# A change to a kernel

A Trainium2 kernel in raw Bass for eight cores. Each change is traced through the code before it is run; then its result is given, and at the end why.

## The inputs

From the reference program:

~~~python
kernel_name = 'mk_prb_d1_jaxref_1024_7db675'
def setup_inputs(seed: int = 0):
    np.random.seed(seed)
    _w = jnp.asarray
    def _L0_attn_setup():
        import jax, jax.numpy as jnp
        import numpy as np
        D_MODEL = 1024
        N_HEADS = 16
        D_LATENT = 256
        HEAD_DIM = D_MODEL // N_HEADS
        def apply_rope(x):
            B, T, H, D = x.shape
            inv_freq = 1.0 / 10000.0 ** (jnp.arange(0, D, 2, dtype=jnp.float32) / D)
            t = jnp.arange(T, dtype=jnp.float32)
            freqs = t[:, None] * inv_freq[None, :]
            sin_f = jnp.sin(freqs)[None, :, None, :]
            cos_f = jnp.cos(freqs)[None, :, None, :]
            x1, x2 = jnp.split(x, 2, axis=-1)
            return jnp.concatenate([x1 * cos_f - x2 * sin_f, x1 * sin_f + x2 * cos_f], axis=-1)
        key = jax.random.key(seed)
        ks = jax.random.split(key, 10)
        B, T = (4, 4096)
        s = lambda fan_in: 1.0 / np.sqrt(fan_in)
        return {'x': jax.random.normal(ks[0], (B, T, D_MODEL), dtype=jnp.float32), 'Wq': jax.random.normal(ks[1], (D_MODEL, D_MODEL), dtype=jnp.float32) * s(D_MODEL), 'bq': jnp.zeros((D_MODEL,), jnp.float32), 'Wdown': jax.random.normal(ks[2], (D_MODEL, D_LATENT), dtype=jnp.float32) * s(D_MODEL), 'bdown': jnp.zeros((D_LATENT,), jnp.float32), 'Wup': jax.random.normal(ks[3], (D_LATENT, 2 * D_MODEL), dtype=jnp.float32) * s(D_LATENT), 'bup': jnp.zeros((2 * D_MODEL,), jnp.float32), 'Wout': jax.random.normal(ks[4], (D_MODEL, D_MODEL), dtype=jnp.float32) * s(D_MODEL), 'bout': jnp.zeros((D_MODEL,), jnp.float32)}
    _L0_attn_in = _L0_attn_setup()
    def _L0_ffn_setup():
        import jax, jax.numpy as jnp
        import numpy as np
        B, S, H, E = (2, 8192, 1024, 8)
        SCALE = 0.5
        key = jax.random.key(seed)
        k1, k2 = jax.random.split(key)
        x = jax.random.normal(k1, (B, S, H), dtype=jnp.float32)
        gate_w = jax.random.normal(k2, (E, H), dtype=jnp.float32) * 0.02
        coeff = SCALE * (1.0 + 0.05 * jnp.arange(E, dtype=jnp.float32))
        expert_w = coeff[:, None, None] * jnp.eye(H, dtype=jnp.float32)
        return {'x': x, 'gate_w': gate_w, 'expert_w': expert_w}
    _L0_ffn_in = _L0_ffn_setup()
    _d = {
        "L0_attn_x": _L0_attn_in["x"],
        "L0_attn_Wq": _L0_attn_in["Wq"],
        "L0_attn_bq": _L0_attn_in["bq"],
        "L0_attn_Wdown": _L0_attn_in["Wdown"],
        "L0_attn_bdown": _L0_attn_in["bdown"],
        "L0_attn_Wup": _L0_attn_in["Wup"],
        "L0_attn_bup": _L0_attn_in["bup"],
        "L0_attn_Wout": _L0_attn_in["Wout"],
        "L0_attn_bout": _L0_attn_in["bout"],
        "L0_ffn_gate_w": _L0_ffn_in["gate_w"],
        "L0_ffn_expert_w": _L0_ffn_in["expert_w"],
    }
    _x0 = _d["L0_attn_x"]
    _d["L0_attn_x"] = jax.random.normal(jax.random.fold_in(jax.random.key(seed), 1), (16, 4096, 1024), dtype=_x0.dtype)
    del _x0
    return _d
~~~

## The kernel

This version passes the check below. Parts that the changes do not touch are left out, as marked.

~~~python
import numpy as np
from contextlib import ExitStack
import concourse.bass as bass
import concourse.mybir as mybir
F32 = mybir.dt.float32
BF16 = mybir.dt.bfloat16
I32 = mybir.dt.int32
U32 = mybir.dt.uint32
AF = mybir.ActivationFunctionType
ALU = mybir.AluOpType
AX = mybir.AxisListType
D = 1024
TT = 256
BIG = float(2**30)
EPS = 1e-5
NOROW = 1000000.0
# ... lines 17 to 24 stand in the diff
        for name in ORDER:
            tile = k - 2 if name[0] == "W" else k
            if name[0] == "P":
# ... lines 28 to 32 left out
def build_core(NT):
    ntok = NT*TT
    NS = NT*2
    NB = NS + 7
    NQ = NT*4
    nc = bass.Bass("TRN2", target_bir_lowering=False)
    dram = lambda name, shape, dt, kind: nc.dram_tensor(name, shape, dt, kind=kind).ap()
# ... lines 40 to 49 left out
    ew_d = dram("ew", [8, D, D], F32, "ExternalInput")
    out_d = dram("out", [ntok, D], F32, "ExternalOutput")
    WeB_d = dram("WeB", [8, D, D], BF16, "Internal")
    WeT_d = dram("WeT", [8, 8, 128, D], BF16, "Internal")
# ... lines 54 to 57 left out
    E = ctx.enter_context
    sb = lambda name, shape, dt: E(nc.sbuf_tensor(name, shape, dt))
# ... lines 60 to 62 left out
    XN = [sb(f"XN{h}", [128, D], F32) for h in range(2)]
    HI = [sb(f"HI{h}", [128, D], BF16) for h in range(2)]
    LO = [sb(f"LO{h}", [128, D], BF16) for h in range(2)]
    iotaE = sb("iotaE", [128, 8], F32)
    iotaK = sb("iotaK", [128, NS], F32)
    iotaR = sb("iotaR", [128, 128], F32)
    iotaB = sb("iotaB", [128, NB], F32)
    tokv = sb("tokv", [128, NS], F32)
    itmp = sb("itmp", [128, 128], I32)
    Ltri = sb("Ltri", [128, 128], BF16)
    ones = sb("ones", [128, 128], BF16)
    m8 = sb("m8", [128, NS], F32)
    e8 = sb("e8", [128, NS], F32)
# ... lines 76 to 78 left out
    pos = sb("pos", [128, NS], F32)
    posi = sb("posi", [128, NS], I32)
    pbi = sb("pbi", [128, NS], I32)
    pbf = sb("pbf", [128, NS], F32)
    prf = sb("prf", [128, NS], F32)
    ebw = sb("ebw", [1, 8*NB], F32)
    ebf = sb("ebf", [1, NB], F32)
    ebi = sb("ebi", [1, NB], I32)
    tbl = sb("tbl", [128, NB], F32)
    tbn = sb("tbn", [128, NB], F32)
# ... lines 89 to 108 stand in the diff
    bqc = s1("bqc", [128, 8], F32)
    bkr = s1("bkr", [128, 8], F32)
    bk8 = s1("bk8", [128, 8], F32)
    bdc = s1("bdc", [128, 2], F32)
    BNS = s1("BNS", [128, 24], F32)
    MV = s1("MV", [128, 4], F32)
    RS = s1("RS", [128, 2], F32)
    LV = s1("LV", [128, 2], F32)
    warm = s1("warm", [128, 1], F32)
    NM = s1("NM", [128, 32], F32)
# ... lines 119 to 125 stand in the diff
    GW = Kx[1][0:8, 0:2048].bitcast(F32)
    GWh, GWl = Qx[1][0:8, 0:D], Qx[1][0:8, D:2*D]
    p1.close()
    WeS = [sb(f"WeS{kc}", [128, 8, D], BF16) for kc in range(8)]
    GTr = [sb(f"GTr{r}", [128, D], BF16) for r in range(3)]
    Gr = [HI[0], HI[1], LO[0], LO[1]] + [sb(f"Gr{r}", [128, D], BF16) for r in range(2)]
    Rr = [sb(f"Rr{r}", [128, D], F32) for r in range(NG)]
    ps = lambda name, shape, dt: E(nc.psum_tensor(name, shape, dt))
    SB = [ps(f"SB{r}", [128, 512], F32) for r in range(2)]
    AVB = ps("AVB", [128, 512], F32)
    DB = [ps(f"DB{r}", [128, 512], F32) for r in range(3)]
    PTB = ps("PTB", [128, 1024], BF16)
    TB = ps("TB", [128, 1024], BF16)
    U = unit_numbers(NT)
    sem = lambda name: E(nc.semaphore(name))
    s_c = sem("const_step"); s_id = sem("identity_done"); s_mk = sem("masks_done"); s_const = sem("const_done"); s_mkst = sem("mask_stored")
    s_wq = [sem(f"wq_loaded{j}") for j in range(4)]; s_wdn = sem("wdown_loaded"); s_wuk = sem("wupk_loaded"); s_wuv = sem("wupv_loaded")
    s_wo = sem("wout_loaded"); s_bias = sem("bias_loaded"); s_gf = sem("gate_loaded"); s_brow = sem("bout_rows_loaded"); s_bv = sem("v_bias_rows_loaded")
    s_bk8 = sem("bk8_done"); s_gt = sem("gate_split"); s_gtt = sem("gate_transposed"); s_gte = sem("gate_T_evacuated"); s_x = [sem(f"x_loaded{r}") for r in range(XR)]
    s_bn = sem("bn_done"); s_mv = sem("mean_var_done"); s_lv = sem("ln_var_done"); s_rs = sem("rstd_done"); s_xn = sem("xn_done"); s_xa = sem("x_plus_xn"); s_xs = sem("xsum_done")
    s_hi = sem("hi_done"); s_lo = sem("lo_done")
    s_his = [sem(f"hi_stored{h}") for h in range(2)]
    s_tt = sem("x_transposed"); s_tev = sem("xT_evacuated")
    s_dense = sem("dense_done"); s_df = [sem(f"dense_evacuated{b}") for b in range(3)]
    s_qmv = sem("q_odd_moved"); s_kmv = sem("k_odd_moved"); s_qmk = sem("q_mask_back"); s_kmk = sem("k_mask_back")
    s_vst = [sem(f"v_stored{h}") for h in range(2)]; s_v8 = [sem(f"v8_loaded{h}") for h in range(2)]
    s_smm = sem("scores_done"); s_max = sem("max_done"); s_sub = sem("max_subtracted"); s_exp = sem("exp_done")
    s_sum = sem("p_summed"); s_rd = sem("recip_done"); s_v0 = sem("v_zeros_done")
    s_scl = sem("p_scaled"); s_pt = sem("p_transposed"); s_ptev = sem("pT_evacuated")
    s_av = sem("av_done"); s_avev = sem("av_evacuated")
# ... lines 156 to 162 stand in the diff
    s_sc = [sem(f"rows_scattered{r}") for r in range(NG)]
    s_bt = sem("block_transposed"); s_btev = sem("block_T_evacuated"); s_bm = sem("block_mm"); s_badd = sem("block_added")
    block = E(nc.Block())
    def q_cols(b, grp):
# ... lines 167 to 177 stand in the diff
        g.memset(epsc[:, :], EPS)
        g.memset(Ltri[:, :], 1.0)
        g.iota(itmp[:, 0:128], pattern=[[1, 128]], base=0, channel_multiplier=0).then_inc(s_c, 1)
# ... lines 181 to 185 left out
        g.memset(ones[:, :], 1.0).then_inc(s_c, 1)
# ... lines 187 to 195 left out
        for kc in range(2):
            g.dma_start(WupK[:, kc*D:(kc+1)*D].rearrange("p (h d) -> p h d", d=64),
                        Wup_d.rearrange("(k p) (h u d) -> k p u h d", p=128, u=2, d=64)[kc, :, 0]).then_inc(s_wuk, 16)
        load_wq(2)
        load_wq(3)
        def lo(i, h):
            g.wait_ge(s_hi, 2*i + h + 1)
            if i:
                g.wait_ge(s_tt, 4*(i-1) + h + 3)
            g.tensor_tensor(LO[h][:, :], XN[h][:, :], HI[h][:, :], ALU.subtract).then_inc(s_lo, 1)
        def scale(n):
            g.wait_ge(s_rd, n + 1)
            p3 = Pb[n % 3][:, :].rearrange("p (g x) -> p g x", g=8)
            r3 = R4[:, (n % 4)*8:(n % 4)*8+8].unsqueeze(2).broadcast_to([128, 8, 64])
            g.tensor_tensor(p3, p3, r3, ALU.mult).then_inc(s_scl, 1)
        def x_sum(i, h):
            k = 2*i + h
            xs = X[i % XR][:, h*D:(h+1)*D]
            g.wait_ge(s_xn, k + 1)
            g.tensor_tensor(xs, xs, XN[h][:, :], ALU.add).then_inc(s_xa, 1)
            if k == 0:
# ... lines 217 to 222 stand in the diff
            for par in range(2):
                g.dma_start(WupV[:, kc*D+par*512:kc*D+par*512+512].rearrange("p (c d) -> p c d", d=64),
                            wup[kc, :, 1, par]).then_inc(s_wuv, 16)
# ... lines 226 to 230 left out
        g.dma_start(WoutS[:, :].rearrange("p (k f) -> p k f", k=8),
                    Wout_d.rearrange("(k p) f -> p k f", p=128)).then_inc(s_wo, 16)
        for h in range(2):
            x_sum(0, h)
        g.affine_select(out=Ltri[:, :], in_=Ltri[:, :], compare_op=ALU.is_gt, fill=0.0,
                        base=0, pattern=[[1, 128]], channel_multiplier=-1)
        g.tensor_copy(iotaR[:, :], itmp[:, 0:128])
        g.tensor_copy(iotaB[:, :], itmp[:, 0:NB])
        g.tensor_scalar(iotaK[:, :], itmp[:, 0:NS], 128.0, None, ALU.mult)
        g.tensor_scalar(iotaE[:, :], itmp[:, 0:8], -8.0, None, ALU.add).then_inc(s_c, 1)
        g.wait_ge(s_c, 3)
# ... lines 242 to 262 stand in the diff
                g.wait_ge(s_bt, j - NG + 1)
            g.indirect_dma_start(out=Gr[j % NG][:, :], out_offset=None, in_=xh_d,
                                 in_offset=bass.IndirectOffsetOnAxis(ap=idx[:, j:j+1], axis=0),
                                 bounds_check=bound, oob_is_err=False).then_inc(s_g[j % NG], 16)
        def gather_rows(j):
            if j >= NG:
                g.wait_ge(s_sc[j % NG], 16*(j//NG))
# ... lines 270 to 281 stand in the diff
            if i >= NT - XR:
                g.wait_ge(s_o1[i % XR], 32*(i//XR + 1))
        for j in range(NG - 2):
            gather_rows(j)
        for j in range(NB):
            if j + NG - 1 < NB:
                gather_hi(j + NG - 1)
            if j + NG - 2 < NB:
# ... lines 290 to 294 left out
        for r in range(NG):
            g.wait_ge(s_sc[r], 16*((NB - 1 - r)//NG + 1))
    @block.sync
    def sp(sy):
        def load_x(i):
            if i >= XR:
                sy.wait_ge(s_o1[i % XR], 32*(i//XR))
            sy.dma_start(X[i % XR][:, :].rearrange("p (h f) -> p h f", f=D),
                         x_d[i*TT:(i+1)*TT, :].rearrange("(h p) f -> p h f", p=128)).then_inc(s_x[i % XR], 16)
        def store_rows(i, h):
            u = U["W" + str(2*h + 1), i]
            sy.wait_ge(s_df[u % 3], u//3 + 1)
            u = U["W" + str(2*h), i]
            sy.wait_ge(s_df[u % 3], u//3 + 1)
            sy.dma_start(out_d[i*TT+h*128:i*TT+(h+1)*128, :],
                         X[i % XR][:, h*D:(h+1)*D]).then_inc(s_o1[i % XR], 16)
        def store_hi(i, h):
            sy.wait_ge(s_hi, 2*i + h + 1)
            sy.dma_start(xh_d[i*TT+h*128:i*TT+(h+1)*128, :], HI[h][:, :]).then_inc(s_his[h], 16)
        def transpose_we(m):
            e, c, r = m//8, m % 8, m % 4
            if m % 8 == 0:
                sy.wait_ge(s_web[e], 16)
            if m >= 4:
                sy.wait_ge(s_wst[r], 16*(m//4))
            sy.dma_start(WXS[r][:, :], WeB_d[e][:, c*128:(c+1)*128], transpose=True).then_inc(s_wx[r], 16)
        def store_we(m):
# ... lines 322 to 327 stand in the diff
        load_x(1)
        bv = bup_d.rearrange("(c o u d) -> u o c d", o=2, u=2, d=64)
        for par in range(2):
            sy.dma_start(bvB[:, par*512:par*512+512].rearrange("p (c d) -> p c d", d=64),
# ... lines 332 to 338 left out
        for r in range(2):
            sy.dma_start(Qx[r][64:68, 2048:4096], mk_d[0]).then_inc(s_mkst, 16)
            sy.dma_start(Kx[r][64:68, 2048:4096], mk_d[1]).then_inc(s_mkst, 16)
        done_x = 0
        for k in range(NT + 2):
# ... lines 344 to 350 stand in the diff
                    transpose_we(m)
# ... lines 352 to 362 stand in the diff
                for m in range(4*(k-3), 4*(k-3)+4):
                    transpose_we(m)
                    done_x = m + 1
            if k + 2 < NT:
                load_x(k + 2)
            if i < NT:
                b = i % 2
                for j in range(4):
                    u = U["Q" + str(j), i]
                    sy.wait_ge(s_df[u % 3], u//3 + 1)
# ... lines 373 to 378 stand in the diff
                    u = U["K" + str(j), i]
                    sy.wait_ge(s_df[u % 3], u//3 + 1)
                sy.dma_start(Kx[b][0:64, 2048:4096], Kx[b][64:128, 0:2048]).then_inc(s_kmv, 16)
                for h in range(2):
                    for j in range(2):
                        u = U["V" + str(2*h + j), i]
# ... lines 385 to 387 left out
                    sy.dma_start(v_d[b, h*128:(h+1)*128, :], VST[h][:, :]).then_inc(s_vst[h], 16)
                    if h == 0:
                        sy.wait_ge(s_kmv, 16*(i+1))
                        sy.dma_start(Kx[b][64:68, 0:2048], mk_d[1]).then_inc(s_kmk, 16)
                        if k + 1 < NT:
                            store_hi(k + 1, 1)
                    sy.wait_ge(s_vst[h], 16*(i+1))
                    if i >= 2:
                        sy.wait_ge(s_av, 4*(i-1))
                    for o in range(2):
# ... lines 398 to 411 stand in the diff
            if u >= 3:
                t.wait_ge(s_df[u % 3], u//3)
            return DB[u % 3]
        def transposes(i, j):
            h, low = TORD[j]//2, TORD[j] % 2
            if low:
# ... lines 418 to 422 left out
            src = LO[h] if low else HI[h]
            for c in range(8):
                last = t.transpose(TB[:, c*128:(c+1)*128], src[:, c*128:(c+1)*128], identb[:, :])
            last.then_inc(s_tt, 1)
        def q_unit(i, j):
            db = bank(U["Q" + str(j), i])
            if i == 0:
                t.wait_ge(s_wq[j], 16)
            for c in (2*j, 2*j + 1):
                for kc in range(8):
                    last = t.matmul(db[:, (c % 2)*TT:(c % 2)*TT+TT], WqS[:, kc*D+c*128:kc*D+(c+1)*128],
                                    xnT[i % 2][:, kc*TT:(kc+1)*TT], start=(kc == 0), stop=(kc == 7))
            last.then_inc(s_dense, 1)
        def lat_unit(i):
            db = bank(U["lat", i])
# ... lines 438 to 440 left out
            for c in range(2):
                for kc in range(8):
                    last = t.matmul(db[:, c*TT:(c+1)*TT], WdownS[:, kc*256+c*128:kc*256+(c+1)*128],
                                    xnT[i % 2][:, kc*TT:(kc+1)*TT], start=(kc == 0), stop=(kc == 7))
            last.then_inc(s_dense, 1)
        def gate_unit(i):
            db = bank(U["gate", i])
# ... lines 448 to 450 left out
            for h in range(2):
                for src, low in ((xnT[i % 2], 0), (loT, 1)):
                    for kc in range(8):
                        last = t.matmul(db[:, h*16:(h+1)*16], src[:, kc*TT+h*128:kc*TT+(h+1)*128],
                                        GT[:, kc*16:(kc+1)*16], start=(low == 0 and kc == 0), stop=(low == 1 and kc == 7))
            last.then_inc(s_dense, 1)
        def k_unit(i, j):
            db = bank(U["K" + str(j), i])
# ... lines 459 to 462 left out
            for c in (2*j, 2*j + 1):
                for kc in range(2):
                    last = t.matmul(db[:, (c % 2)*TT:(c % 2)*TT+TT], WupK[:, kc*D+c*128:kc*D+(c+1)*128],
                                    latT[:, kc*TT:(kc+1)*TT], start=(kc == 0), stop=(kc == 1))
            last.then_inc(s_dense, 1)
        def v_unit(i, j):
            db = bank(U["V" + str(j), i])
# ... lines 470 to 472 left out
            for kc in range(2):
                last = t.matmul(db[:, :], latT[:, kc*TT+h*128:kc*TT+(h+1)*128],
                                WupV[:, kc*D+par*512:kc*D+par*512+512], start=(kc == 0), stop=(kc == 1))
            last.then_inc(s_dense, 1)
        def w_unit(i, j):
            db = bank(U["W" + str(j), i])
# ... lines 479 to 482 left out
            for c in range(8):
                last = t.matmul(db[:, :], OST[i % 2][:, c*TT+h*128:c*TT+(h+1)*128],
                                WoutS[:, c*D+half*512:c*D+half*512+512], start=(c == 0), stop=(c == 7))
            last.then_inc(s_dense, 1)
        def scores(n):
# ... lines 488 to 495 left out
            for blk in range(4):
                for o in range(2):
                    for a2 in range(2):
                        grp = q*16 + blk*4 + a2*2 + o
                        last = t.matmul(SB[n % 2][a2*64:a2*64+64, blk*128+o*64:blk*128+o*64+64],
                                        q_cols(i % 2, grp), k_cols(i % 2, grp), start=True, stop=True)
            last.then_inc(s_smm, 1)
        def p_transposes(n):
            t.wait_ge(s_scl, n + 1)
# ... lines 505 to 508 left out
            for gg in range(4):
                last = t.transpose(PTB[:, gg*128:(gg+1)*128], Pb[n % 3][:, gg*128:(gg+1)*128], identb[:, :])
            last.then_inc(s_pt, 1)
        def av(n):
# ... lines 513 to 520 left out
            for blk in range(4):
                for a2 in range(2):
                    grp = q*8 + blk*2 + a2
                    for o in range(2):
                        v8 = V8[i % 2][o][:, grp*64:grp*64+64]
                        cols = blk*128 + a2*64 + o*32
                        for par in range(2):
                            last = t.matmul(AVB[par*64:par*64+64, cols:cols+32], v8,
# ... lines 529 to 539 stand in the diff
        t.wait_ge(s_gt, 2)
        for kc in range(8):
            for low, src in ((0, GWh), (1, GWl)):
                last = t.transpose(PTB[:, kc*16+low*8:kc*16+low*8+8], src[:, kc*128:(kc+1)*128], identb[0:8, 0:8])
        last.then_inc(s_gtt, 1)
        for k in range(NT + 2):
            p, w, nxt = k < NT, 0 <= k - 2 < NT, k + 1 < NT
            for s in range(8):
                n = 4*(k-1) + s//2
                if s % 2 == 0 and 0 <= n < NQ:
                    scores(n)
                if p and s == 0:
                    lat_unit(k)
                if p and s == 1:
                    q_unit(k, 1)
# ... lines 555 to 560 stand in the diff
                    v_unit(k, 1)
                if w and s == 4:
                    w_unit(k - 2, 0)
# ... lines 564 to 571 left out
                if s % 2 == 0 and 0 <= n - 1 < NQ:
                    p_transposes(n - 1)
                if s % 2 == 1 and 0 <= n - 1 < NQ:
# ... lines 575 to 583 left out
                    k_unit(k, 3)
                    v_unit(k, 0)
                if p and s == 5:
# ... lines 587 to 601 stand in the diff
            t.wait_ge(s_g[j % NG], 16*(j//NG + 1))
            if j >= 2:
                t.wait_ge(s_btev, j - 1)
            for c in range(8):
                last = t.transpose(TBS[j % 2][:, c*128:(c+1)*128], Gr[j % NG][:, c*128:(c+1)*128], identb[:, :])
            last.then_inc(s_bt, 1)
        t.wait_ge(s_idx, 1)
        t.wait_ge(s_ebi, 1)
        for u in (len(U) - 1, len(U) - 2, len(U) - 3):
# ... lines 611 to 618 left out
        for j in range(NB):
            reg = r_next
            e = t.snap(reg, donate=True, min_val=0, max_val=7)
            if j + 1 < NB:
# ... lines 623 to 625 left out
            if j < 8:
                t.wait_ge(s_we[j], 128)
# ... lines 628 to 631 left out
            for half in range(2):
                for kc in range(8):
                    w = WeS[kc][:, bass.ds(e, 1), half*512:half*512+512]
                    last = t.matmul(SETS[j % 3][half][:, :], GTr[j % 3][:, kc*128:(kc+1)*128], w,
                                    start=(kc == 0), stop=(kc == 7))
                    held.add(last.concise().split("R[")[1].split("]")[0])
                last.then_inc(s_bm, 1)
# ... lines 639 to 643 left out
    def act(a):
# ... lines 645 to 649 left out
        def rstd(i, h):
# ... lines 651 to 655 left out
            a.activation(RS[:, h:h+1], LV[:, h:h+1], AF.Exp, scale=-0.5).then_inc(s_rs, 1)
        def hi(i, h):
            a.wait_ge(s_xn, 2*i + h + 1)
            if i:
                a.wait_ge(s_tt, 4*(i-1) + h + 1)
                a.wait_ge(s_his[h], 16*i)
                a.wait_ge(s_lo, 2*(i-1) + h + 1)
            a.copy(HI[h][:, :], XN[h][:, :]).then_inc(s_hi, 1)
        def t_evac(i, j):
            h, low = TORD[j]//2, TORD[j] % 2
            a.wait_ge(s_tt, 4*i + j + 1)
            dst = loT if low else xnT[i % 2]
            a.copy(dst[:, :].rearrange("p (c x) -> p c x", x=TT)[:, :, h*128:(h+1)*128],
                   TB[:, :].rearrange("p (c x) -> p c x", x=128)).then_inc(s_tev, 1)
        def lat_evac(i):
            u = U["lat", i]
            a.wait_ge(s_dense, u + 1)
            if i == 0:
                a.wait_ge(s_bias, 64)
            for c in range(2):
                last = a.activation(latT[:, c*TT:(c+1)*TT], DB[u % 3][:, c*TT:(c+1)*TT], AF.Identity,
                                    bias=bdc[:, c:c+1])
            last.then_inc(s_df[u % 3], 1)
        def gate_evac(i):
            u = U["gate", i]
            a.wait_ge(s_dense, u + 1)
            a.copy(SC[:, 32*i:32*i+32], DB[u % 3][:, 0:32]).then_inc(s_df[u % 3], 1)
        def k_evac(i, j):
            u = U["K" + str(j), i]
            a.wait_ge(s_dense, u + 1)
            if i >= 2 and j == 0:
                a.wait_ge(s_smm, 4*(i-1))
# ... lines 688 to 690 left out
            for c in (2*j, 2*j + 1):
                last = a.activation(Kx[i % 2][:, c*TT:(c+1)*TT].rearrange("p (t g) -> p t g", t=4),
                                    DB[u % 3][:, (c % 2)*TT:(c % 2)*TT+TT].rearrange("p (g t) -> p t g", t=4),
                                    AF.Identity, bias=bk8[:, c:c+1], scale=0.125)
            last.then_inc(s_df[u % 3], 1)
        def av_evac(n):
            i, q = n//4, n % 4
            a.wait_ge(s_av, n + 1)
            if q == 0 and i >= 2:
                a.wait_ge(s_dense, U["W3", i-2] + 1)
# ... lines 701 to 708 left out
        def pt_evac(n):
            a.wait_ge(s_pt, n + 1)
            if n >= 2:
                a.wait_ge(s_av, n - 1)
# ... lines 713 to 723 left out
        for k in range(NT + 2):
            p = k < NT
            for s in range(8):
# ... lines 727 to 731 left out
                if s % 2 == 0 and 0 <= n < NQ:
# ... lines 733 to 735 left out
                if s % 2 == 0 and 0 <= n - 1 < NQ:
                    pt_evac(n - 1)
                if s % 2 == 1 and 0 <= n - 1 < NQ:
# ... lines 739 to 747 left out
                if k + 1 < NT and s in (2, 4):
                    hi(k + 1, s//2 - 1)
                if k + 1 < NT and s >= 4:
# ... lines 751 to 757 stand in the diff
                a.wait_ge(s_bm, 2*(j-2))
            a.copy(GTr[j % 3][:, :], TBS[j % 2][:, :]).then_inc(s_btev, 1)
    @block.vector
    def dve(v):
        def ln_stats(i, h):
            k = 2*i + h
            if h == 0:
                v.wait_ge(s_x[i % XR], 16*(i//XR + 1))
            xs = X[i % XR][:, h*D:(h+1)*D]
# ... lines 767 to 770 left out
        def ln_norm(i, h):
            k = 2*i + h
            xs = X[i % XR][:, h*D:(h+1)*D]
            v.wait_ge(s_rs, k + 1)
            if i:
                v.wait_ge(s_xa, 2*(i-1) + h + 1)
                v.wait_ge(s_hi, 2*(i-1) + h + 1)
                v.wait_ge(s_lo, 2*(i-1) + h + 1)
            v.tensor_scalar(XN[h][:, :], xs, MV[:, 2*h:2*h+1], RS[:, h:h+1],
                            ALU.subtract, ALU.mult).then_inc(s_xn, 1)
        def q_evac(i, j):
            u = U["Q" + str(j), i]
            v.wait_ge(s_dense, u + 1)
            if i >= 2 and j == 0:
                v.wait_ge(s_smm, 4*(i-1))
# ... lines 786 to 788 left out
            v.tensor_tensor(dst, src, bias, ALU.add).then_inc(s_df[u % 3], 1)
        def w_evac(i, j):
            u = U["W" + str(j), i]
            h, half = j//2, j % 2
            v.wait_ge(s_dense, u + 1)
            xs = X[i % XR][:, h*D+half*512:h*D+half*512+512]
            if j == 0:
                v.wait_ge(s_xs, 2*i + 2)
            v.tensor_tensor(xs, DB[u % 3][:, :], xs, ALU.add).then_inc(s_df[u % 3], 1)
        def row_max(n):
            v.wait_ge(s_smm, n + 1)
# ... lines 800 to 803 left out
            v.tensor_tensor(s3, s3, nm.unsqueeze(2).broadcast_to([128, 8, 64]), ALU.add).then_inc(s_sub, 1)
        def p_sum(n):
            v.wait_ge(s_exp, n + 1)
            if n >= 4:
                v.wait_ge(s_scl, n - 3)
            su = SU[:, (n % 4)*8:(n % 4)*8+8]
            v.tensor_reduce(su, Pb[n % 3][:, :].rearrange("p (g x) -> p g x", g=8), AX.X, ALU.add).then_inc(s_sum, 1)
            v.wait_ge(s_sum, n + 1)
            v.reciprocal(R4[:, (n % 4)*8:(n % 4)*8+8], su).then_inc(s_rd, 1)
        def v_evac(i, j):
            u = U["V" + str(j), i]
            h, par = j//2, j % 2
            v.wait_ge(s_dense, u + 1)
            if i and par == 0:
                v.wait_ge(s_vst[h], 16*i)
            if i == 0 and j == 0:
                v.wait_ge(s_bv, 32)
            v.tensor_tensor(VST[h][:, par*512:par*512+512], DB[u % 3][:, :], bvB[:, par*512:par*512+512],
                            ALU.add).then_inc(s_df[u % 3], 1)
        fA, fB = XN[0][:, 0:8*NS], XN[0][:, 512:512+8*NS]
        fC, fD = XN[1][:, 0:8*NS], XN[1][:, 512:512+8*NS]
        OH = HI[0][:, 0:8*NS]
        step = [0]
        def done(inst):
            inst.then_inc(s_so, 1)
            step[0] += 1
            v.wait_ge(s_so, step[0])
        def choose():
            u = U["gate", NT - 1]
# ... lines 833 to 838 stand in the diff
            se = lambda f: f.rearrange("p (s e) -> p s e", e=8)
            sc3 = SC[:, :].rearrange("p (s x) -> p s x", x=16)
            iE = iotaE[:, :].unsqueeze(1).broadcast_to([128, NS, 8])
            done(v.tensor_tensor(se(fA), sc3[:, :, 0:8], sc3[:, :, 8:16], ALU.add))
            done(v.tensor_reduce(m8[:, :], se(fA), AX.X, ALU.max))
            done(v.tensor_tensor(se(fB), se(fA), m8[:, :].unsqueeze(2).broadcast_to([128, NS, 8]), ALU.is_equal))
            done(v.tensor_tensor(se(fB), se(fB), iE, ALU.mult))
# ... lines 846 to 870 stand in the diff
            done(v.tensor_reduce(nb[:, :], es(b), AX.X, ALU.add))
            done(v.tensor_scalar(nb[:, :], nb[:, :], 1.0, None, ALU.max))
            done(v.tensor_copy(pfx[0][:, :], nb[:, :]))
            for r, k in enumerate((1, 2, 4)):
                src, dst = pfx[r % 2], pfx[(r + 1) % 2]
                v.tensor_copy(dst[:, 0:k], src[:, 0:k])
# ... lines 877 to 882 stand in the diff
            done(v.tensor_tensor(se(fB), se(fB), se(OH), ALU.mult))
            done(v.tensor_reduce(pos[:, :], se(fB), AX.X, ALU.add))
            done(v.tensor_copy(posi[:, :], pos[:, :]))
            done(v.tensor_scalar(pbi[:, :], posi[:, :], 7, None, ALU.logical_shift_right))
            done(v.tensor_copy(pbf[:, :], pbi[:, :]))
            done(v.scalar_tensor_tensor(prf[:, :], pbf[:, :], -128.0, pos[:, :], ALU.mult, ALU.add))
            eb3 = ebw[:, :].rearrange("p (j e) -> p j e", e=8)
            done(v.tensor_tensor(eb3, iotaB[0:1, :].unsqueeze(2).broadcast_to([1, NB, 8]),
# ... lines 891 to 909 stand in the diff
                v.memset(Gr[r][:, :], 0.0)
            v.memset(Gr[3][:, :], 0.0).then_inc(s_z, 1)
        for r in range(2):
            v.memset(V8[r][0][64:128, :], 0.0)
            last = v.memset(V8[r][1][0:64, :], 0.0)
        last.then_inc(s_v0, 1)
# ... lines 916 to 924 left out
        v.tensor_scalar(bk8[:, :], bkr[:, :], 0.125, None, ALU.mult).then_inc(s_bk8, 1)
        for k in range(NT + 2):
            p, w = k < NT, 0 <= k - 2 < NT
            for s in range(8):
                n = 4*(k-1) + s//2
                if s % 2 == 0 and 0 <= n < NQ:
# ... lines 931 to 936 stand in the diff
                    ln_norm(k + 1, s//2 - 1)
                if w and s in (5, 7):
                    w_evac(k - 2, s - 5)
                if s % 2 == 0 and 0 <= n < NQ:
                    p_sum(n)
                if p and s in (3, 5):
                    v_evac(k, s - 3)
                if k + 1 < NT and s in (1, 3):
# ... lines 945 to 959 stand in the diff
        for j in range(NB):
            v.wait_ge(s_r[j % NG], 16*(j//NG + 1))
            for half in range(2):
                v.wait_ge(s_bm, 2*j + half + 1)
                rs = Rr[j % NG][:, half*512:half*512+512]
                v.tensor_tensor(rs, SETS[j % 3][half][:, :], rs, ALU.add).then_inc(s_badd, 1)
# ... lines 966 to 998 left out
~~~

## The check

Each version is built for the chip and then run in the instruction-level simulator with its race detector on. The run must end, and the outputs must be finite and agree with the reference within bounds. A version can fail by a data race, a semaphore race, a deadlock, NaN or inf, wrong values, a read of memory that it has not written, or a refusal by the build. The simulator fills memory that was never written with NaN and refuses most reads of bytes that still belong to an earlier tile.

## Change 1, to the kernel above

~~~diff
--- before.py
+++ after.py
@@ -17,8 +17,8 @@
 XR = 5
 NG = 6
 TORD = (0, 2, 1, 3)
-ORDER = ("lat", "gate", "Q0", "Q1", "K0", "K1", "Q2", "K2", "Q3", "K3", "V0", "V1", "W0", "W1", "V2", "V3",
-         "W2", "W3", "PSP", "PST")
+ORDER = ("lat", "gate", "Q0", "Q1", "K0", "K1", "Q2", "K2", "PSP", "PST", "Q3", "K3", "V0", "V1", "W0", "W1",
+         "V2", "V3", "W2", "W3")
 def unit_numbers(NT):
     number = {}
     for k in range(NT + 2):
@@ -89,20 +89,27 @@
     idx = sb("idx", [128, NB], U32)
     p1 = ExitStack()
     s1 = lambda name, shape, dt: p1.enter_context(nc.sbuf_tensor(name, shape, dt))
+    xnT, Qx, Kx, V8 = [None]*2, [None]*2, [None]*2, [None]*2
+    LA, LB = (NT - 2) % 2, (NT - 1) % 2
+    WXS = [p1.enter_context(nc.sbuf_tensor(f"WXS{r}", [128, D], BF16, is_transpose_dest=True)) for r in range(4)]
+    loT = s1("loT", [128, 8*TT], BF16)
+    xnT[LA] = s1(f"xnT{LA}", [128, 8*TT], BF16)
     WqS = s1("WqS", [128, 8*D], BF16)
+    xnT[LB] = s1(f"xnT{LB}", [128, 8*TT], BF16)
     WdownS = s1("WdownS", [128, 8*256], BF16)
     WupK = s1("WupK", [128, 2*D], BF16)
     WupV = s1("WupV", [128, 2*D], BF16)
-    xnT = [s1(f"xnT{r}", [128, 8*TT], BF16) for r in range(2)]
-    loT = s1("loT", [128, 8*TT], BF16)
-    WXS = [p1.enter_context(nc.sbuf_tensor(f"WXS{r}", [128, D], BF16, is_transpose_dest=True)) for r in range(4)]
+    Qx[LA] = s1(f"Qx{LA}", [128, 4096], BF16)
+    Kx[LA] = s1(f"Kx{LA}", [128, 4096], BF16)
+    V8[LA] = [s1(f"V8{b}{LA}", [128, 32*64], BF16) for b in range(2)]
+    VST = [s1(f"VST{h}", [128, D], BF16) for h in range(2)]
+    bvB = s1("bvB", [128, D], F32)
+    Qx[LB] = s1(f"Qx{LB}", [128, 4096], BF16)
+    Kx[LB] = s1(f"Kx{LB}", [128, 4096], BF16)
+    WoutS = s1("WoutS", [128, 8*D], BF16)
+    V8[LB] = [s1(f"V8{b}{LB}", [128, 32*64], BF16) for b in range(2)]
+    OST = [s1(f"OST{r}", [128, 8*TT], BF16) for r in range(2)]
     latT = s1("latT", [128, 2*TT], BF16)
-    VST = [s1(f"VST{h}", [128, D], BF16) for h in range(2)]
-    Qx = [s1(f"Qx{r}", [128, 4096], BF16) for r in range(2)]
-    Kx = [s1(f"Kx{r}", [128, 4096], BF16) for r in range(2)]
-    V8 = [[s1(f"V8{b}{r}", [128, 32*64], BF16) for b in range(2)] for r in range(2)]
-    WoutS = s1("WoutS", [128, 8*D], BF16)
-    OST = [s1(f"OST{r}", [128, 8*TT], BF16) for r in range(2)]
     Pb = [s1(f"P{r}", [128, 512], BF16) for r in range(3)]
     PT = [s1(f"PT{r}", [128, 512], BF16) for r in range(2)]
     GT = s1("GT", [128, 128], BF16)
@@ -119,7 +126,6 @@
     SU = s1("SU", [128, 32], F32)
     R4 = s1("R4", [128, 32], F32)
     mkQ, mkK = OST[0][0:4, :], OST[1][0:4, :]
-    bvB = s1("bvB", [128, D], F32)
     boB = s1("boB", [128, D], F32)
     XO = {r: s1(f"X{r}", [128, 2*D], F32) for r in (2, 3, 4, 0, 1)}
     X = [XO[r] for r in range(XR)]
@@ -156,7 +162,7 @@
     s_o1 = [sem(f"rows_stored{r}") for r in range(XR)]
     s_web = [sem(f"we_cast{e}") for e in range(8)]; s_wx = [sem(f"we_transposed{r}") for r in range(4)]
     s_wst = [sem(f"we_stored{r}") for r in range(4)]
-    s_so = sem("sort_step"); s_oh = sem("onehot_done"); s_hot = sem("slot_onehots"); s_tbm = sem("table_mm")
+    s_so = sem("sort_step"); s_oh = sem("onehot_done"); s_hot = sem("numbers_of_slots"); s_rk = sem("rank_onehots"); s_he = sem("block_onehots"); s_tbm = sem("table_mm")
     s_idx = sem("table_done"); s_ebi = sem("block_experts_done"); s_z = sem("gather_rows_zeroed")
     s_we = [sem(f"we_loaded{e}") for e in range(8)]
     s_g = [sem(f"hi_gathered{r}") for r in range(NG)]; s_r = [sem(f"rows_gathered{r}") for r in range(NG)]
@@ -167,11 +173,12 @@
         return Qx[b][0:68, :].rearrange("p (x g) -> p g x", g=64)[:, grp]
     def k_cols(b, grp):
         return Kx[b][0:68, :].rearrange("p (o c t g) -> p g t o c", o=2, c=8, t=4)[:, grp]
-    HR = [HI[1][:, r*256:(r+1)*256].bitcast(F32) for r in range(4)]
-    HB = [(LO[0] if r < 2 else LO[1])[:, (r % 2)*2*NB:(r % 2 + 1)*2*NB].bitcast(F32) for r in range(4)]
-    def hot_slices(slot):
-        per = NS//8
-        return (max(0, slot - 1)*per, slot*per) if 1 <= slot <= 8 else (0, 0)
+    HR = [HI[1], LO[0]]
+    HB = [XN[r][:, :].bitcast(BF16)[:, 0:16*NB] for r in range(2)]
+    HE = [XN[r][:, :].bitcast(BF16)[:, 16*NB:24*NB] for r in range(2)]
+    NBAT = NS//8
+    def hot_batches(k, slot):
+        return range((slot - 1)*NBAT//4, slot*NBAT//4) if k == NT and 1 <= slot <= 4 else ()
     @block.gpsimd
     def pool(g):
         g.memset(identb[:, :], 0.0)
@@ -217,6 +224,8 @@
                 g.wait_ge(s_brow, 16)
             g.wait_ge(s_xa, k + 1)
             g.tensor_tensor(xs, xs, boB[:, :], ALU.add).then_inc(s_xs, 1)
+        def cast_we(e):
+            g.dma_start(WeB_d[e], ew_d[e]).then_inc(s_web[e], 16)
         lo(0, 0)
         lo(0, 1)
         for kc in range(2):
@@ -242,21 +251,6 @@
         g.iota(itmp[:, 0:NS], pattern=[[128, NS]], base=1, channel_multiplier=1).then_inc(s_c, 1)
         g.wait_ge(s_c, 4)
         g.tensor_copy(tokv[:, :], itmp[:, 0:NS]).then_inc(s_const, 1)
-        for k in range(NT + 2):
-            if 1 <= k <= 16 and k % 2 == 1 and k//2 < 8:
-                g.dma_start(WeB_d[k//2], ew_d[k//2]).then_inc(s_web[k//2], 16)
-            for s in range(8):
-                n = 4*(k-1) + s//2
-                if s % 2 == 0 and 0 <= n < NQ:
-                    scale(n)
-                if s == 0 and 1 <= k < NT:
-                    x_sum(k, 1)
-                if s == 6 and k + 1 < NT:
-                    x_sum(k + 1, 0)
-                if k + 1 < NT and s in (3, 5):
-                    lo(k + 1, (s - 3)//2)
-        for e in range((NT + 2)//2 if NT < 16 else 8, 8):
-            g.dma_start(WeB_d[e], ew_d[e]).then_inc(s_web[e], 16)
         bound = g.to_reg(ntok - 1)
         def gather_hi(j):
             if j >= NG:
@@ -270,12 +264,40 @@
             g.indirect_dma_start(out=Rr[j % NG][:, :], out_offset=None, in_=out_d,
                                  in_offset=bass.IndirectOffsetOnAxis(ap=idx[:, j:j+1], axis=0),
                                  bounds_check=bound, oob_is_err=False).then_inc(s_r[j % NG], 16)
-        g.wait_ge(s_idx, 1)
-        for h in range(2):
-            g.wait_ge(s_his[h], 16*NT)
-        g.wait_ge(s_z, 1)
-        for j in range(4):
-            gather_hi(j)
+        def first_gathers():
+            g.wait_ge(s_idx, 1)
+            for h in range(2):
+                g.wait_ge(s_his[h], 16*NT)
+            g.wait_ge(s_z, 1)
+            for j in range(4):
+                gather_hi(j)
+        def numbers(b):
+            g.wait_ge(s_he, b + 1)
+            he = HE[b % 2].rearrange("p (s j) -> p s j", s=8)
+            hb = HB[b % 2].rearrange("p (u s j) -> p u s j", u=2, s=8)
+            g.tensor_tensor(hb[:, 0], he, tokv[:, 0:1].unsqueeze(2).broadcast_to([128, 8, NB]), ALU.mult)
+            g.tensor_tensor(hb[:, 1], he, iotaR[:, b*8:b*8+8].unsqueeze(2).broadcast_to([128, 8, NB]),
+                            ALU.mult).then_inc(s_hot, 1)
+        for k in range(NT + 2):
+            if k % 2 == 1 and k <= min(15, NT - 3):
+                cast_we(k//2)
+            if k == NT - 2:
+                for e in range((min(15, NT - 3) + 1)//2, 8):
+                    cast_we(e)
+            for s in range(8):
+                n = 4*(k-1) + s//2
+                if s % 2 == 0 and 0 <= n < NQ:
+                    scale(n)
+                if s == 0 and 1 <= k < NT:
+                    x_sum(k, 1)
+                if s == 6 and k + 1 < NT:
+                    x_sum(k + 1, 0)
+                if k + 1 < NT and s in (3, 5):
+                    lo(k + 1, (s - 3)//2)
+                for b in hot_batches(k, s):
+                    numbers(b)
+                if k == NT and s == 7:
+                    first_gathers()
         g.wait_ge(s_z, 2)
         gather_hi(4)
         for i in range(NT):
@@ -322,6 +344,10 @@
             e, c, r = m//8, m % 8, m % 4
             sy.wait_ge(s_wx[r], 16*(m//4 + 1))
             sy.dma_start(WeT_d[e, c], WXS[r][:, :]).then_inc(s_wst[r], 16)
+        def load_we(kc, end=0):
+            for e in range(8):
+                for c in range(kc, max(end, kc + 1)):
+                    sy.dma_start(WeS[c][:, e], WeT_d[e, c]).then_inc(s_we[e], 16)
         load_x(0)
         sy.dma_start(GW, gw_d).then_inc(s_gf, 16)
         sy.dma_start(boB[:, :], bout_d.partition_broadcast(128)).then_inc(s_brow, 16)
@@ -344,7 +370,7 @@
             i = k
             if k >= 3:
                 store_rows(k - 3, 1)
-            if k == NT:
+            if k == NT - 1:
                 for m in range(max(0, done_x - 4), done_x):
                     store_we(m)
                 for m in range(done_x, 64):
@@ -352,11 +378,14 @@
                     store_we(m)
                 for r in range(4):
                     sy.wait_ge(s_wst[r], 16*16)
-                sy.wait_ge(s_dense, U["V3", NT-1] + 1)
-                for e in range(8):
-                    for kc in range(3):
-                        sy.dma_start(WeS[kc][:, e], WeT_d[e, kc]).then_inc(s_we[e], 16)
-            if 3 <= k < 19 and k < NT:
+                sy.wait_ge(s_dense, U["gate", NT-1] + 1)
+                load_we(0)
+            if k == NT:
+                sy.wait_ge(s_av, NQ - 4)
+                for h in range(2):
+                    sy.wait_ge(s_vst[h], 16*NT)
+                load_we(4)
+            if 3 <= k < 19 and k < NT - 1:
                 for m in range(4*(k-3), 4*(k-3)+4):
                     if m >= 4:
                         store_we(m - 4)
@@ -373,6 +402,9 @@
                 sy.dma_start(Qx[b][0:64, 2048:4096], Qx[b][64:128, 0:2048]).then_inc(s_qmv, 16)
                 if k + 1 < NT:
                     store_hi(k + 1, 0)
+                else:
+                    sy.wait_ge(s_dense, U["Q3", i] + 1)
+                    load_we(1)
                 sy.wait_ge(s_qmv, 16*(i+1))
                 sy.dma_start(Qx[b][64:68, 0:2048], mk_d[0]).then_inc(s_qmk, 16)
                 for j in range(4):
@@ -398,14 +430,20 @@
                         sy.dma_start(V8[b][o][o*64:o*64+64, h*1024:(h+1)*1024].rearrange("p (g d) -> p g d", d=64),
                                      v_d[b, h*128:(h+1)*128, :].rearrange(
                                          "(g o t) (q d) -> o (t q) g d", o=2, t=4, d=64)[o]).then_inc(s_v8[h], 16)
+            if k == NT - 1:
+                sy.wait_ge(s_dense, U["V3", k] + 1)
+                load_we(2)
+                sy.wait_ge(s_smm, NQ - 4)
+                load_we(3)
             if k >= 2 and k - 2 < NT:
                 store_rows(k - 2, 0)
+            if k == NT:
+                sy.wait_ge(s_smm, NQ)
+                load_we(5)
         store_rows(NT - 1, 1)
         sy.wait_ge(s_dense, len(U))
         sy.wait_ge(s_av, NQ)
-        for e in range(8):
-            for kc in range(3, 8):
-                sy.dma_start(WeS[kc][:, e], WeT_d[e, kc]).then_inc(s_we[e], 16)
+        load_we(6, 8)
     @block.tensor
     def pe(t):
         def bank(u):
@@ -529,11 +567,15 @@
                                             PT[n % 2][:, blk*128+a2*64+par*32:blk*128+a2*64+par*32+32],
                                             start=True, stop=True)
             last.then_inc(s_av, 1)
-        def table_mm(slot):
-            for s in range(*hot_slices(slot)):
-                t.wait_ge(s_hot, s + 1)
-                t.matmul(TB[:, 0:2*NB].bitcast(F32), HR[s % 4], HB[s % 4],
-                         start=(s == 0), stop=(s == NS - 1)).then_inc(s_tbm, 1)
+        def table_mm(b):
+            t.wait_ge(s_hot, b + 1)
+            t.wait_ge(s_rk, b + 1)
+            hb = HB[b % 2].rearrange("p (u s j) -> p s u j", u=2, s=8)
+            for s in range(8):
+                last = t.matmul(TB[:, 0:4*NB].bitcast(F32).rearrange("p (u j) -> p u j", u=2),
+                                HR[b % 2][:, s*128:s*128+128], hb[:, s],
+                                start=(b == 0 and s == 0), stop=(b == NBAT - 1 and s == 7))
+            last.then_inc(s_tbm, 1)
         t.wait_ge(s_id, 1)
         for j in range(4):
             transposes(0, j)
@@ -555,6 +597,13 @@
                 if p and s == 2:
                     k_unit(k, 1)
                     q_unit(k, 2)
+                if k == NT - 1 and s == 3:
+                    t.wait_ge(s_const, 1)
+                    t.wait_ge(s_oh, 1)
+                    db = bank(U["PSP"])
+                    t.matmul(db[:, 0:8*NS], Ltri[:, :], HI[0][:, 0:8*NS], start=True, stop=True).then_inc(s_dense, 1)
+                    db = bank(U["PST"])
+                    t.matmul(db[:, 0:8*NS], ones[:, :], HI[0][:, 0:8*NS], start=True, stop=True).then_inc(s_dense, 1)
                 if p and s == 3:
                     q_unit(k, 3)
                 if p and s == 4:
@@ -587,15 +636,8 @@
                     v_unit(k, 2)
                 if nxt and s >= 4:
                     transposes(k + 1, s - 4)
-                if k >= NT:
-                    table_mm(8*(k - NT) + s - 1)
-                if k == NT - 1 and s == 7:
-                    t.wait_ge(s_const, 1)
-                    t.wait_ge(s_oh, 1)
-                    db = bank(U["PSP"])
-                    t.matmul(db[:, 0:8*NS], Ltri[:, :], HI[0][:, 0:8*NS], start=True, stop=True).then_inc(s_dense, 1)
-                    db = bank(U["PST"])
-                    t.matmul(db[:, 0:8*NS], ones[:, :], HI[0][:, 0:8*NS], start=True, stop=True).then_inc(s_dense, 1)
+                for b in hot_batches(k, s - 1):
+                    table_mm(b)
         SETS = [(DB[0], DB[1]), (DB[2], AVB), (SB[0], SB[1])]
         TBS = [TB, PTB]
         def block_transposes(j):
@@ -751,7 +793,6 @@
                     t_evac(k + 1, s - 4)
         TBS = [TB, PTB]
         a.wait_ge(s_dense, len(U))
-        a.wait_ge(s_o1[2], 32*((NT - 1 - 2)//XR + 1))
         for j in range(NB):
             a.wait_ge(s_bt, j + 1)
             if j >= 3:
@@ -833,6 +874,7 @@
             v.wait_ge(s_df[u % 3], u//3 + 1)
             v.wait_ge(s_hi, 2*NT)
             v.wait_ge(s_lo, 2*NT)
+            v.wait_ge(s_xa, 2*NT)
             v.wait_ge(s_tt, 4*NT)
             for h in range(2):
                 v.wait_ge(s_his[h], 16*NT)
@@ -846,25 +888,28 @@
             done(v.tensor_reduce(e8[:, :], se(fB), AX.X, ALU.min))
             v.tensor_tensor(se(OH), e8[:, :].unsqueeze(2).broadcast_to([128, NS, 8]), iE,
                             ALU.is_equal).then_inc(s_oh, 1)
-        def slots():
+        es = lambda f: f.rearrange("p (e s) -> p e s", e=8)
+        se = lambda f: f.rearrange("p (s e) -> p s e", e=8)
+        steps = (1, 2, 4, 8, 16, 32)[:NS.bit_length() - 1]
+        total = (fC, fD)[len(steps) % 2]
+        spare = (fD, fC)[len(steps) % 2]
+        def counts():
             u = U["PSP"]
             v.wait_ge(s_dense, u + 2)
             v.tensor_copy(fA, DB[u % 3][:, 0:8*NS]).then_inc(s_df[u % 3], 1)
             u = U["PST"]
-            es = lambda f: f.rearrange("p (e s) -> p e s", e=8)
-            se = lambda f: f.rearrange("p (s e) -> p s e", e=8)
             sev = lambda f: f.rearrange("p (s e) -> p e s", e=8)
             v.tensor_copy(es(fC), sev(DB[u % 3][:, 0:8*NS]))
             last = v.tensor_copy(es(fB), sev(DB[u % 3][:, 0:8*NS]))
             last.then_inc(s_df[u % 3], 1)
             v.wait_ge(s_df[u % 3], u//3 + 1)
             a, b = fC, fD
-            k = 1
-            while k < NS:
+            for k in steps:
                 v.tensor_copy(es(b)[:, :, 0:k], es(a)[:, :, 0:k])
                 done(v.tensor_tensor(es(b)[:, :, k:NS], es(a)[:, :, k:NS], es(a)[:, :, 0:NS-k], ALU.add))
                 a, b = b, a
-                k *= 2
+        def bases():
+            a, b = total, spare
             tot = es(a)[:, :, NS-1:NS]
             done(v.tensor_tensor(es(b), tot.broadcast_to([128, 8, NS]),
                                  iotaK[:, :].unsqueeze(1).broadcast_to([128, 8, NS]), ALU.is_gt))
@@ -877,6 +922,8 @@
                 done(v.tensor_tensor(dst[:, k:8], src[:, k:8], src[:, 0:8-k], ALU.add))
             done(v.tensor_tensor(pfx[0][:, :], pfx[1][:, :], nb[:, :], ALU.subtract))
             done(v.tensor_scalar(base[:, :], pfx[0][:, :], 128.0, None, ALU.mult))
+        def slots():
+            a = total
             done(v.tensor_tensor(es(a), es(a), es(fB), ALU.subtract))
             done(v.tensor_tensor(se(fB), se(fA), es(a).rearrange("p e s -> p s e"), ALU.add))
             done(v.tensor_tensor(se(fB), se(fB), base[:, :].unsqueeze(1).broadcast_to([128, NS, 8]), ALU.add))
@@ -891,19 +938,21 @@
                                  pfx[0][0:1, :].unsqueeze(1).broadcast_to([1, NB, 8]), ALU.is_ge))
             done(v.tensor_reduce(ebf[:, :], eb3, AX.X, ALU.add))
             v.tensor_scalar(ebi[:, :], ebf[:, :], -1.0, None, ALU.add).then_inc(s_ebi, 1)
-        def slot_onehots(slot):
-            for s in range(*hot_slices(slot)):
-                if s >= 4:
-                    v.wait_ge(s_tbm, s - 3)
-                if s == 0:
-                    v.wait_ge(s_const, 1)
-                v.tensor_scalar(HR[s % 4], iotaR[:, :], prf[:, s:s+1], None, ALU.is_equal)
-                v.tensor_scalar(HB[s % 4], iotaB[:, :], pbf[:, s:s+1], tokv[:, s:s+1],
-                                ALU.is_equal, ALU.mult).then_inc(s_hot, 1)
+        def onehots(b):
+            if b >= 2:
+                v.wait_ge(s_tbm, b - 1)
+            v.tensor_tensor(HE[b % 2].rearrange("p (s j) -> p s j", s=8),
+                            iotaB[:, :].unsqueeze(1).broadcast_to([128, 8, NB]),
+                            pbf[:, b*8:b*8+8].unsqueeze(2).broadcast_to([128, 8, NB]), ALU.is_equal).then_inc(s_he, 1)
+            v.tensor_tensor(HR[b % 2][:, :].rearrange("p (s r) -> p s r", s=8),
+                            iotaR[:, :].unsqueeze(1).broadcast_to([128, 8, 128]),
+                            prf[:, b*8:b*8+8].unsqueeze(2).broadcast_to([128, 8, 128]), ALU.is_equal).then_inc(s_rk, 1)
         def table():
-            v.wait_ge(s_tbm, NS)
-            done(v.tensor_scalar(tbn[:, :], TB[:, 0:2*NB].bitcast(F32), 0.0, NOROW, ALU.is_equal, ALU.mult))
-            done(v.scalar_tensor_tensor(tbl[:, :], TB[:, 0:2*NB].bitcast(F32), -1.0, tbn[:, :], ALU.add, ALU.add))
+            v.wait_ge(s_tbm, NBAT)
+            low, high = TB[:, 0:2*NB].bitcast(F32), TB[:, 2*NB:4*NB].bitcast(F32)
+            done(v.tensor_scalar(tbn[:, :], low, 0.0, NOROW, ALU.is_equal, ALU.mult))
+            done(v.scalar_tensor_tensor(tbl[:, :], low, -1.0, tbn[:, :], ALU.add, ALU.add))
+            done(v.scalar_tensor_tensor(tbl[:, :], high, 128.0, tbl[:, :], ALU.mult, ALU.add))
             done(v.tensor_scalar(tbl[:, :], tbl[:, :], 0.0, None, ALU.max))
             v.tensor_copy(idx[:, :], tbl[:, :]).then_inc(s_idx, 1)
             for r in range(3):
@@ -931,6 +980,8 @@
                     row_max(n)
                 if p and s < 4:
                     q_evac(k, s)
+                if k == NT - 1 and s == 3:
+                    counts()
                 if p and s in (4, 6):
                     v_evac(k, s - 3)
                 if k + 1 < NT and s in (2, 4):
@@ -945,15 +996,18 @@
                     ln_stats(k + 1, s//2)
                 if w and s in (5, 7):
                     w_evac(k - 2, s - 4)
-                if k == NT - 1 and s == 4:
+                if k == NT - 1 and s == 1:
                     choose()
-                if k == NT and s == 0:
+                if k == NT - 1 and s == 5:
+                    bases()
+                if k == NT - 1 and s == 7:
                     slots()
-                if k >= NT:
-                    slot_onehots(8*(k - NT) + s)
-                if k == NT + 1 and s == 2:
+                for b in hot_batches(k, s):
+                    onehots(b)
+                if k == NT and s == 5:
                     table()
-        v.wait_ge(s_o1[2], 32*((NT - 1 - 2)//XR + 1))
+        v.wait_ge(s_scl, NQ)
+        v.wait_ge(s_xs, 2*NT)
         v.memset(Gr[4][:, :], 0.0)
         v.memset(Gr[5][:, :], 0.0).then_inc(s_z, 1)
         SETS = [(DB[0], DB[1]), (DB[2], AVB), (SB[0], SB[1])]
~~~

### Trace

1. Hunks in order.
   - ORDER moves PSP and PST between K2 and Q3.
   - The p1 buffers are reordered and bvB moves up.
   - New semaphores are s_rk and s_he; s_hot is reused.
   - HR, HB and HE become bf16 batches in HI[1], LO[0] and XN.
   - Pool: casts and loop are regrouped, `numbers` and `first_gathers` added.
   - SP: WeS loads are split by kc and issued earlier.
   - PE: batched `table_mm`; PSP/PST at k=NT-1, s=3.
   - ACT drops the s_o1[2] wait.
   - DVE: `choose` at s=1, `counts` 3, `bases` 5, `slots` 7; `onehots` at k=NT, s=1..4; `table` at s=5; the last memsets wait on s_scl and s_xs.

2. Sizes. 16*4096 tokens over eight cores give 8192 each, so NT=32, NS=64, NB=71, NQ=128, NBAT=8, LA=0, LB=1.

3. Do the WeS slots (16384 bytes per partition each) match the new layout?
   - WeS0 = WXS 8192 + loT 4096 + xnT[0] 4096.
   - WeS1 = WqS.
   - WeS2 = xnT[1] + WdownS + WupK + WupV, 4096 each.
   - WeS3 = Qx[0] + Kx[0].
   - WeS4 = V8[0] 8192 + VST 4096 + bvB 4096.
   - WeS5 = Qx[1] + Kx[1].
   - WeS6 = WoutS.
   - WeS7 = V8[1] + OST.

   Alignment padding before WXS could only move WeS earlier, into bytes freed sooner.

4. Is each load late enough?
   - load_we(0) follows `s_wst[r], 16*16` and gate(31), the last reader of loT; xnT[0] ended with tile 30.
   - load_we(1) follows Q3(31).
   - load_we(2) follows V3(31), after lat and all K on PE.
   - load_we(3) waits s_smm 124, exactly tile 30's last scores.
   - load_we(4) waits s_av 124 (V8[0]) and s_vst 16*32; bvB's last read is a v_evac, and the printed V-unit lookup precedes each VST store (its wait is left out).
   - load_we(5) waits s_smm 128.
   - load_we(6, 8) waits all of s_dense and s_av 128.

   Matmuls complete in program order by the Trainium skill's TensorE page, so these counts cover earlier readers. Each expert gets eight increments of 16, and PE waits for 128. Closed.

5. Bytes after 128 KiB: latT 0–1024, Pb to 4096, PT to 6144, GT to 6400, small tiles to about 7020, boB to about 11116, then X[2].
   - GTr covers 0–6144. ACT's `s_dense, len(U)` comes after the last p_transposes and av, and Pb's scale precedes p_transposes. X[2] is untouched, so the dropped wait guarded nothing here.
   - Gr[4] and Gr[5] cover 6144–10240: GT, biases, R4, boB. R4's last reader is closed by `s_scl, NQ`, boB's by `s_xs, 2*NT`. bk8 and bdc were read by ACT evacuations that later PE bank waits, and then DVE's dense waits, follow.
   - Rr starts at 10240, and gather_rows comes after the s_o1 waits.

6. `choose` at k=31, s=1. XN is overwritten by fA to fD. The last XN reader on Pool is x_sum(31,1), issued at k=31, s=0 behind scale(120), whose p_sum is DVE's s=0. The new `v.wait_ge(s_xa, 2*NT)` closes it. s_tt and s_his are met by work of k=30. It also needs ACT's gate evacuation; the call lies in left-out lines. K0 reuses the gate's bank on PE, so an early evacuation is already required.

7. Does inserting PSP/PST deadlock the DB banks? Order: K1, Q2, K2, PSP, PST, Q3, K3, V0. PSP needs K1's evacuation, PST needs Q2's, Q3 needs K2's, K3 needs PSP's, V0 needs PST's. DVE at s=3 runs q_evac(31,3) before counts; Q3 does not need PSP freed, so that order is harmless. K3 and V0 then come after counts can run. Earlier, Q3 needed only K1's evacuation; now it needs K2's before the av of s=3. If ACT's k_evac(k,2) stood after av_evac at s=3, there would be a cycle. Those lines are left out; the verdict cannot rest on them. s_df increments stay serial per bank.

8. Scan steps: NS.bit_length()-1 = 6, steps 1..32, six swaps, so the result is in fC. `total` = (fC, fD)[0] = fC, spare fD. fB and fA survive until `slots`. Counts waits on PST's s_df before reading. Closed.

9. The removed `v.wait_ge(s_const, 1)`: who orders iotaB and iotaR before onehots? PE waits s_const before PSP, and counts waits on that dense count. Pool's own tokv read follows s_he, so it inherits the same order.

10. Batches.
   - b=0: DVE writes HE[0] (XN columns 1136–1703 of 2048), raises s_he, then HR[0]. Pool writes HB[0], columns 0–1135, then s_hot. PE waits s_hot and s_rk.
   - b=2 waits s_tbm 1, which implies PE and numbers(0) are finished with the slot.
   - b=7 waits s_tbm 6.

   PE runs batches at s=2..5, and table at DVE s=5 waits 8. At s=2 DVE's onehots(2) sits after p_sum, and PE reaches table_mm(0) on scores and scale that DVE and Pool have already passed. At s=5 DVE runs w_evac 0 and 1 before table, so PE's W bank waits can be met. No cycle.

11. Values. Output is 2×71 fp32, 568 bytes of TB's 2 KiB bank. tokv[:,0] = p+1 ≤ 128 and iotaR = 0..63 are exact in bf16. Each slot has at most one token: low = p+1, high = s, so low − 1 + 128·high is the row; low = 0 gives NOROW. One `start` and one `stop` over 64 matmuls. Each DVE op has one PSUM input. TB is next written after PE waits s_idx.

12. Gathers. first_gathers at k=32, s=7 follows the last scale (s=6), so waiting on s_idx starves nobody. Gr[0..3] are zeroed after s_tbm 8. HR's HI[1] and LO[0] were freed by s_tt and s_his.

13. Weighing. No printed line yields a fault. The riskiest new access is WeS loads over live p1 buffers, closed by the waits of step 4. The remaining doubt is ACT's order around K2 at k=31, a deadlock if wrong. The printed units all mirror the PE order, so a pass is forecast.

Verdict before the run: it passes the check (chance of passing: 81 in 100).

### Result

The version passed the check.

## Why change 1 passed

A near version failed with a data race:

~~~text
RaceCondition: Single-core race (core 0)
WRITE(XN0) without proper synchronization with prior op READ(XN0) which is Pool instruction #350, but this WRITE is only synchronized with Pool instructions through #349.
Prior Instruction I-774 :  PL TensorTensor out=[dt.float32@X1_set:[[2048, 128], [1, 1024]]] in=[dt.float32@X1_set:[[2048, 128], [1, 1024]], dt.float32@XN0_set:[[1024, 128], [1, 1024]]] op=AluOpType.add  update:S[x_plus_xn]++1
Current Instruction I-28230 : DVE TensorTensor out=[dt.float32@XN0_set:[[1024, 128], [1, 512]]] in=[dt.float32@SC_set:[[1024, 128], [16, 64], [1, 8]], dt.float32@SC_set+8:[[1024, 128], [16, 64], [1, 8]]] op=AluOpType.add  update:S[sort_step]++1
~~~

From that version to this one:

~~~diff
--- before.py
+++ after.py
@@ -875,4 +875,5 @@
             v.wait_ge(s_hi, 2*NT)
             v.wait_ge(s_lo, 2*NT)
+            v.wait_ge(s_xa, 2*NT)
             v.wait_ge(s_tt, 4*NT)
             for h in range(2):
@@ -980,4 +981,6 @@
                 if p and s < 4:
                     q_evac(k, s)
+                if k == NT - 1 and s == 3:
+                    counts()
                 if p and s in (4, 6):
                     v_evac(k, s - 3)
@@ -996,6 +999,4 @@
                 if k == NT - 1 and s == 1:
                     choose()
-                if k == NT - 1 and s == 3:
-                    counts()
                 if k == NT - 1 and s == 5:
                     bases()
~~~

The easiest place to break was `choose()`, moved from `s == 4` to `s == 1` of the last tile. Its first operation writes `fA`, half of XN0, while Pool may still be in `x_sum(31, 0)`, which adds XN0 into X[1] (31 % 5 = 1).

At `s == 4` the passing kernel was covered without a wait of its own. `q_evac(31, 3)` waits for Q3's count, PE runs Q3 after `p_transposes(120)`, and that waits `s_scl` at 121. `scale(120)` stands after `x_sum(31, 0)` on Pool.

At `s == 1` the latest such evidence is `p_transposes(119)`, so `s_scl` 120. `scale(119)` stands just before that `x_sum`. The near version's message names this pair: Pool #350 reads XN0 with `update:S[x_plus_xn]`, and the DVE write (I-28230, `update:S[sort_step]`) is synchronized only through #349.

The near version lacks `v.wait_ge(s_xa, 2*NT)`. Its other difference, `counts()` standing after `v_evac(31, 0)` at `s == 3`, lies later in DVE's order and has no part in this race. By the code that place is a second fault, a circular wait: `v_evac(31, 0)` waits for V0, and V0 takes the bank of PST, which only `counts()` frees. With the wait on `s_xa`, `choose()` waits for all 64 additions, the last being `x_sum(31, 1)`. It cannot stall: Pool reaches that addition after `scale(120)`, whose `p_sum(120)` is DVE work of `s == 0`.

The deciding rule, that a write needs a wait covering the other engine's earlier read, comes from the message; the Trainium skill likewise calls engines independent unless a semaphore stands between them.

On a chip. No chip run of this version is shown, and a pass in the simulator leaves that open.

The trace in hindsight. The forecast was right. Step 6 decided the reported race, and step 7's bank order covers the place of `counts()`: step 6 named XN as overwritten by `choose`, the Pool `x_sum` as its last reader, and `v.wait_ge(s_xa, 2*NT)` as the closing line, and it showed that the wait can be met.

The layout sums, the 124 and 128 counts, the six scan swaps and the 568 bytes recount correctly. Step 7 left ACT's evacuation order around K2 open because those lines are left out; the run ending settles that no such cycle exists. Steps 4 and 6 likewise leaned on left-out waits, in the VST stores and the gate evacuation call. Step 13 ranked the WeS loads as the riskiest access, whereas the near run broke at `choose`.

To carry over. When work that reuses a buffer as scratch is moved earlier in a software pipeline, list every engine that still reads the buffer and find the count that covers the last read, because an order inherited through later units at the old place may be gone.
